# A change to a kernel

A Trainium2 kernel in Tile for eight cores. Each change is traced through the code before it is run; then its result is given, and at the end why.

## The inputs

From the reference program:

~~~python
kernel_name = 'mk_adj_resnorm_d1_adj_r2_d9d0b1'
_drawn_inputs = setup_float32
def setup_float32(seed: int=0):
    np.random.seed(seed)
    _w = jnp.asarray
    def _rec_inputs():
        import jax
        import jax.numpy as jnp
        _gk = jax.random.key(0)
        x = -0.0005207 + 1.001 * jax.random.normal(jax.random.fold_in(_gk, 1), (8192, 128), jnp.float32)
        _a = jax.random.bernoulli(jax.random.fold_in(_gk, 2), 0.000488281, (8192, 8192))
        _a = jnp.logical_or(_a, jnp.swapaxes(_a, -1, -2))
        _a = jnp.logical_or(_a, jnp.eye(8192, dtype=bool))
        _af = _a.astype(jnp.float32)
        adj = _af
        return (x, adj)
    x, adj = _rec_inputs()
    def _L0_gnn_setup():
        import jax, jax.numpy as jnp
        import numpy as np
        NEG_INF = -9000000000000000.0
        NEG_SLOPE = 0.2
        key = jax.random.key(0)
        k1, k2, k3, k4 = jax.random.split(key, 4)
        N, d_in, d_out = (4096, 128, 128)
        x = jax.random.normal(k1, (N, d_in), dtype=jnp.float32)
        adj = jax.random.randint(k2, (N, N), 0, 2).astype(jnp.float32)
        W = jax.random.normal(k3, (d_in, d_out), dtype=jnp.float32) * (1.0 / np.sqrt(d_in))
        a = jax.random.normal(k4, (2 * d_out,), dtype=jnp.float32) * (1.0 / np.sqrt(2 * d_out))
        return {'x': x, 'adj': adj, 'W': W, 'a': a}
    _L0_gnn_all = _L0_gnn_setup()
    _L0_gnn_in = {k: v for k, v in _L0_gnn_all.items() if k in ('W', 'a')}
    del _L0_gnn_all
    return {'x': x, 'adj': adj, 'L0_gnn_W': _L0_gnn_in['W'], 'L0_gnn_a': _L0_gnn_in['a']}
def setup_float32(seed=0):
    import zlib
    import numpy as np
    out = dict(_drawn_inputs(seed))
    spreads = {}
    factors = {}
    for name, (base, spread) in spreads.items():
        noise = np.random.default_rng([zlib.crc32(name.encode()), seed]).standard_normal(out[name].shape)
        drawn = base * np.exp(spread * noise) if base else spread * noise
        out[name] = jnp.asarray(drawn.astype(out[name].dtype))
    for name, factor in factors.items():
        out[name] = (out[name] * factor).astype(out[name].dtype)
    return out
def setup_inputs():
    return {k: jnp.asarray(v).astype(jnp.bfloat16) for k, v in setup_float32(0).items()}
~~~

## The kernel

This version passes the check below.

~~~python
from concourse import bass, mybir
from concourse.libnrt import PhysicalAddress, get_dma_mask_from_physical, logical_to_physical_core_id
BF = mybir.dt.bfloat16
F32 = mybir.dt.float32
Alu = mybir.AluOpType
Act = mybir.ActivationFunctionType
AX = mybir.AxisListType
ENG = mybir.EngineType
D = 128
R = 1024
RT = R // 128
U = 32
NP = 4
PC = 2
NO = RT // PC
LIM = 40.0
LOGK = -40.0
TCLIP = 100.0
SMIN = -LIM - 0.625
def input_shard_spec():
    return {"adj": (("core_a", "core_b", "hbm"), None), "x": (("core_a", "core_b", "hbm"), None)}
def kernel(tc, ins, outs):
    nc = tc.nc
    x, adj, W, a = ins["x"], ins["adj"], ins["L0_gnn_W"], ins["L0_gnn_a"]
    out = outs[0]
    SYNC = mybir.DependencyInfo(mybir.DependencyClass.Sync, mybir.DependencyReason.DATA)
    order, nb = [], 0
    for c in range(16):
        order.append((0, c))
        if c not in (9, 12):
            order.append((1, nb))
            nb += 1
    order += [(1, c) for c in range(nb, 16)]
    QPOS = 31
    POOL_UNITS = {0, 4, 6, 9, 11, 13, 17}
    PLAN = (
        "T0 G0 T1 S0 W1 T2 G1 P1 M1 W0 T3 W2 T4 W3 S4 M2 G2 T5 M3 W5 W4 M0 G3 T6 D0 T7 S6 M5 W7 V0 T8 G4 W6 "
        "M4 T9 W8 T10 S9 M7 G5 A0 T11 W9 W10 M6 S11 P2 G6 M8 M10 G7 A1 T12 W11 M9 W12 T13 G8 M12 S13 G9 T14 "
        "A2 T15 W13 M11 W14 T16 W15 M14 W16 T17 A3 M15 S17 G10 V1 P3 T18 M13 W18 W17 M16 G11 A4 M18 G12 T19 "
        "A5 T20 M17 W19 T21 W20 M19 W21 T22 M20 W22 M21 G13 T23 A6 T24 W23 T25 M22 W24 M23 W25 G14 M24 V2 T26 "
        "T27 W26 M25 A7 W27 M26 G15 T28 T29 M27 W28 W29 M28 E0 T30 T31 W30 Q0 M29 H0 W31 R0 "
    )
    NBUF = 13
    with (
        tc.sbuf_pool(name="const", bufs=1) as cp,
        tc.sbuf_pool(name="adjp", bufs=NBUF) as ap_,
        tc.sbuf_pool(name="work", bufs=3) as wp,
        tc.psum_pool(name="psum", bufs=1) as pp,
        tc.manual_schedule(),
    ):
        def const(name, shape, dtype=F32):
            return cp.tile(shape, dtype, name=name)
        x_own = const("x_own", [128, RT, D], BF)
        w_sb = const("w_sb", [128, D], BF)
        a_sb = const("a_sb", [128, 2, D], BF)
        ident = const("ident", [128, 128], BF)
        ident_f = const("ident_f", [128, 128])
        zero = const("zero", [128, 512], BF)
        eps = const("eps", [128, 1])
        ones = const("ones", [128, 1], BF)
        smin = const("smin", [128, 2])
        logk = const("logk", [128, 1])
        prod = const("prod", [128, 2, D])
        wa = const("wa", [128, 2])
        wa4 = const("wa4", [128, 4], BF)
        wlo = const("wlo", [128, 2])
        wsb = const("wsb", [128, 2, 128], BF)
        wmean = const("wmean", [128, 1])
        wc = const("wc", [128, D], BF)
        xT = [const(f"xT{al}", [128, 2, 64, 4], BF) for al in range(2)]
        xTn = [xT[n // 4][:].rearrange("d h q t -> d (h q t)")[:, n % 4 * 128:n % 4 * 128 + 128] for n in range(RT)]
        xTo = [xT[al][:].rearrange("d h q t -> d t (h q)") for al in range(2)]
        xw_own = [const(f"xw_own{k}", [128, 2, D], BF) for k in range(NP)]
        xw = const("xw", [128, NP, 8, 2, D], BF)
        c_own = const("c_own", [128, RT])
        bt = const("bt", [128, 8, 2, RT])
        b_col, tcol = bt[:, :, 0, :], bt[:, :, 1, :]
        bt_own = const("bt_own", [128, 2, RT])
        bo, t_own = bt_own[:, 0, :], bt_own[:, 1, :]
        s_own = const("s_own", [128, RT])
        ts0 = const("ts0", [128, RT, 4])
        rb = const("rb", [128, 2, 2, 256], BF)
        adjd = const("adjd", [128, RT], BF)
        ro = const("ro", [128, RT])
        wo = const("wo", [128, RT])
        nod = const("nod", [128, RT])
        dfix = const("dfix", [128, RT])
        dg = const("dg", [128, RT, 128], BF)
        rec = const("rec", [128, D + 1])
        every = const("every", [128, 8, RT, D], BF)
        y_all = const("y_all", [128, RT, D], BF)
        xc = const("xc", [128, RT, D])
        xs = const("xs", [128, RT])
        xm = const("xm", [128, RT])
        zs = const("zs", [128, RT, 2, 64])
        v = const("v", [128, RT, D])
        s_cl = [zs[:, 0:4].rearrange("p t h q -> p (t h q)"), v[:, 0:4].rearrange("p t d -> p (t d)")]
        vj = const("vj", [128, PC, D], BF)
        ss = const("ss", [128, RT])
        tclip = const("tclip", [128, RT])
        sq = const("sq", [128, 8, RT])
        okp = const("okp", [128, 1])
        okb = const("okb", [128, 1], BF)
        cnt = const("cnt", [1, 1], mybir.dt.int32)
        rstd = const("rstd", [128, RT])
        rs = const("rs", [128, RT])
        nc.sync.dma_start(out=x_own[:].rearrange("p (a t) d -> p a t d", a=2), in_=x[:, :].rearrange("(a p t) d -> p a t d", a=2, t=4))
        nc.scalar.dma_start(out=w_sb[:], in_=W[:, :])
        nc.sync.dma_start(out=a_sb[:], in_=a[:].rearrange("(o k d) -> o k d", o=1, k=2).to_broadcast([128, 2, D]))
        adj_v = adj[:, :].rearrange("(a p t) (r k j) -> p a t k r j", a=2, t=4, r=8, k=NP)
        adj_t = []
        def load_adj(after=None, part=None):
            u = len(adj_t) - (part == 1)
            if part != 1:
                adj_t.append(ap_.tile([128, 4, 2, 256], BF, name="at"))
            at = adj_t[u]
            al, c = order[u]
            k, r = c // 4, c % 4 * 2
            i = slice(0, 2) if part is None else slice(part, part + 1)
            ld = nc.sync.dma_start(out=at[:, :, i], in_=adj_v[:, al, :, k, r:r + 2, :][:, :, i])
            if after is not None:
                tc.add_manual_dep(ld.ins, after.ins.name, SYNC, reason="behind the exchange")
        for _ in range(2):
            load_adj()
        load_adj(part=0)
        pid = nc.sync.partition_id()
        nc.gpsimd.memset(ident[:], 1.0)
        nc.gpsimd.affine_select(out=ident[:], in_=ident[:], pattern=[[-1, 128]], compare_op=Alu.is_equal,
                                fill=0.0, base=0, channel_multiplier=1)
        nc.vector.memset(zero[:], 0.0)
        nc.vector.memset(logk[:], LOGK)
        nc.vector.memset(smin[:, 0:1], -SMIN)
        nc.vector.memset(smin[:, 1:2], LOGK - 0.8 * SMIN)
        nc.vector.memset(eps[:], 1e-5)
        nc.vector.memset(ones[:], 1.0)
        nc.vector.tensor_copy(ident_f[:], ident[:])
        y_every = nc.dram_tensor("y_every", [128, 8, RT * D], BF)
        ccm = tc.collective(replica_groups=[list(range(8))], shared_outs=[bt[:], xw[:], every[:], y_every[:]], sems=2 + NP + NO)
        cc = ccm.__enter__()
        PT = [pp.tile([128, 2, 1024], BF, name=f"pt{i}") for i in range(3)]
        def pt_bf(i):
            return PT[i % 3][:].rearrange("p h (e t q) -> p h e t q", e=4, t=4)
        def pt_f32(i):
            return PT[i % 3][:].bitcast(F32)
        zT = [pp.tile([128, 512], F32, name=f"zT{al}") for al in range(2)]
        sc = zT[1][:, 256:256 + RT * 4].rearrange("p (n k) -> p n k", k=4)
        for _ in range(6):
            nc.tensor.matmul(zT[1][:, :], zero[:, 0:128], zero[:], start=True, stop=True)
        nc.vector.tensor_tensor(prod[:], a_sb[:], w_sb[:].rearrange("p (o d) -> p o d", o=1).to_broadcast([128, 2, D]),
                                Alu.mult)
        nc.vector.tensor_reduce(out=wa[:], in_=prod[:], axis=AX.X, op=Alu.add)
        ptx = [PT[h][:].rearrange("p a (k r) -> p a k r", r=128) for h in range(2)]
        for h in range(2):
            for k in range(4):
                nc.tensor.transpose(ptx[h][:, 0, k, :], x_own[:, h * 4 + k, :], ident[:])
        nc.scalar.activation(vj[:, 0, :], w_sb[:], Act.Copy, accum_out=wmean[:])
        nc.vector.tensor_copy(xTo[0], ptx[0][:, 0, 0:4])
        nc.scalar.copy(xTo[1], ptx[1][:, 0, 0:4])
        nc.gpsimd.tensor_copy(wa4[:, 0:2], wa[:])
        nc.gpsimd.tensor_tensor(wlo[:], wa[:], wa4[:, 0:2], Alu.subtract)
        nc.gpsimd.tensor_copy(wa4[:, 2:4], wlo[:])
        nc.scalar.mul(wmean[:], wmean[:], -1.0 / D)
        nc.scalar.activation(wc[:], w_sb[:], Act.Identity, bias=wmean[:])
        for n in range(RT):
            nc.tensor.matmul(sc[:, n, :], xTn[n], wa4[:], start=True, stop=True)
        for k in range(2):
            nc.vector.tensor_scalar(wsb[:, k, :], zero[:, 0:128], wa4[:, 2 * k:2 * k + 1], None, Alu.add)
        nc.vector.tensor_copy(ts0[:], sc)
        t_inst = nc.vector.tensor_tensor(t_own, ts0[:, :, 1], ts0[:, :, 3], Alu.add)
        nc.vector.tensor_scalar(tclip[:], t_own, TCLIP, -TCLIP, Alu.min, Alu.max)
        nc.scalar.activation(bo, tclip[:], Act.Exp, bias=logk[:], scale=0.8)
        nc.scalar.activation(c_own[:], tclip[:], Act.Exp, scale=0.2)
        pw = pt_f32(0).rearrange("p a (n d) -> p a n d", d=D)
        sbc = [zT[0][:], pt_f32(2)[:, 0, :]]
        def pw_of(n):
            return zT[1][:, n * 128:(n + 1) * 128] if n < 2 else pw[:, n // 4, n % 4, :]
        def mm_xw(n):
            nc.tensor.matmul(pw_of(n), xTn[n], wc[:], start=True, stop=True)
        mm_xw(0)
        mm_xw(1)
        for al in range(2):
            for h in range(2):
                for k in range(2):
                    nc.tensor.matmul(sbc[al][:, h * 256:(h + 1) * 256], wsb[:, k, :],
                                     xT[al][:, h].rearrange("d q t -> d t q"),
                                     start=k == 0, stop=k == 1)
        for n in range(2, RT):
            mm_xw(n)
        def evac_xw(k, engine):
            c = c_own[:, 2 * k:2 * k + 2]
            if k == 1:
                pass
            elif engine is nc.vector:
                nc.vector.tensor_copy(xw_own[k][:, :, D - 1], c)
            else:
                nc.scalar.copy(xw_own[k][:, :, D - 1], c)
            for e in range(2):
                n = 2 * k + e
                src, dst = pw_of(n)[:, 0:D - 1], xw_own[k][:, e, 0:D - 1]
                if engine is nc.vector:
                    last = nc.vector.tensor_scalar(dst, src, c[:, e:e + 1], None, Alu.mult)
                else:
                    last = nc.scalar.activation(dst, src, Act.Copy, scale=c[:, e:e + 1])
            return last
        nc.scalar.activation(s_cl[0], sbc[0], Act.Relu, bias=smin[:, 0:1])
        e_inst = evac_xw(0, nc.vector)
        nc.vector.tensor_scalar(s_cl[1], sbc[1], SMIN, None, Alu.max)
        inc = cc.remote_dma_broadcast_einops(
            bt[:].rearrange("p r i n -> p r (i n)"), bt_own[:].rearrange("p i n -> p (i n)"), remote_sem=cc.sems[0],
            repeat="R p f -> S p R f")
        def send_xw(k):
            inc = cc.remote_dma_broadcast_einops(
                xw[:, k].rearrange("p r e d -> p r (e d)"), xw_own[k][:].rearrange("p n d -> p (n d)"),
                remote_sem=cc.sems[1 + k], repeat="R p f -> S p R f")
            cc.wait_inc(cc.sems[1 + k], inc, acquire=[xw[:, k]])
        send_xw(0)
        cc.wait_inc(cc.sems[0], inc, acquire=[bt[:]])
        for al in range(2):
            rba = rb[:, al].rearrange("p h f -> p (h f)")
            nc.scalar.activation(rba, s_cl[al], Act.Exp, bias=(smin[:, 1:2], logk[:])[al], scale=-0.8)
        for k in range(1, NP):
            evac_xw(k, nc.scalar)
        nc.gpsimd.tensor_copy(rec[:, 0:D - 1], ident_f[:, 0:D - 1])
        nc.gpsimd.tensor_scalar(rec[:, D - 1:D], ident_f[:, D - 1:D], 1.0, None, Alu.subtract)
        nc.gpsimd.tensor_copy(rec[:, D:D + 1], ident_f[:, D - 1:D])
        def scores():
            nc.vector.tensor_tensor(s_own[:], ts0[:, :, 0], ts0[:, :, 2], Alu.add)
            nc.vector.tensor_scalar(wo[:], s_own[:], SMIN, None, Alu.max)
        def diagonal():
            nc.vector.tensor_scalar(nod[:], adjd[:], 0.0, None, Alu.is_le)
            nc.vector.tensor_tensor(wo[:], bo, ro[:], Alu.max)
            nc.vector.tensor_tensor(dfix[:], wo[:], nod[:], Alu.mult)
        def in_range():
            nc.vector.tensor_tensor(sq[:], tcol, tcol, Alu.mult)
            nc.vector.tensor_scalar(sq[:], sq[:], LIM * LIM, None, Alu.is_le)
            nc.vector.tensor_reduce(out=okp[:], in_=sq[:], axis=AX.XY, op=Alu.min)
            nc.vector.tensor_copy(okb[:], okp[:])
        def diag_matrix(n):
            nc.scalar.activation(dg[:, n, :], ident[:], Act.Copy, scale=dfix[:, n:n + 1])
        def row_sum(t):
            nc.scalar.activation(xc[:, t, :], x_own[:, t, :], Act.Copy, accum_out=xs[:, t:t + 1])
        def center(t):
            nc.scalar.activation(xc[:, t, :], x_own[:, t, :], Act.Identity, bias=xm[:, t:t + 1])
        def scores_r():
            nc.scalar.activation(ro[:], wo[:], Act.Exp, bias=logk[:], scale=-0.8)
        def load_diagonal():
            nc.sync.dma_start(
                out=adjd[:], in_=adj[:, :].flatten()[bass.ds(pid * R, R, 8 * R + 1)].rearrange("(n p) -> p n", n=RT))
        jobs = {"D": [load_diagonal], "V": [scores, diagonal, in_range],
                "A": [lambda: [row_sum(t) for t in range(4)], lambda: [row_sum(t) for t in range(4, 8)],
                      lambda: [scores_r(), nc.scalar.mul(xm[:], xs[:], -1.0 / D)],
                      lambda: [center(t) for t in range(4)],
                      lambda: [diag_matrix(n) for n in range(4)], lambda: [diag_matrix(n) for n in range(4, 8)],
                      lambda: [center(t) for t in range(4, 8)],
                      lambda: nc.scalar.activation(rs[:, 0:1], eps[:], Act.Sqrt)]}
        pts, pTs, gts = {}, {}, {}
        def tile_of(c, e):
            return c // 4, c % 4 * 2 + e // 2, e % 2
        def slot(u):
            return u + 1 + (u > QPOS)
        def stage_tr(u):
            at = adj_t[u]
            pt = pt_bf(slot(u))
            for e in range(4):
                for t in range(4):
                    for h in range(2):
                        q = slice(h * 64, (h + 1) * 64)
                        nc.tensor.transpose(pt[:, h, e, t, :], at[q, t, e // 2, e % 2 * 128:e % 2 * 128 + 128], ident[q, q])
            pts[u] = pt
        def stage_g(c):
            gt = wp.tile([128, 2, 2, 4, 256], BF, name="gt", bufs=7)
            gts[c] = gt
            for e in range(4):
                k, r, e2 = tile_of(c, e)
                n = 2 * k + e2
                nc.vector.tensor_scalar(gt[:, :, :, e, :].rearrange("p a h f -> p (a h) f"),
                                        rb[:].rearrange("p a h f -> p (a h) f"), b_col[:, r, n:n + 1], None, Alu.max)
        avs = {}
        def stage_sign(u):
            avs[u] = wp.tile([128, 2048], BF, name="av", bufs=2)
            nc.scalar.activation(avs[u][:], pts[u].rearrange("p h e t q -> p (h e t q)"), Act.Sign)
        def stage_ew(u):
            al, c = order[u]
            if u == U - 1:
                pTs[u] = wp.tile([128, 2, 4, 256], BF, name="pT", bufs=7)
                for part in range(2):
                    f = lambda ap: ap.rearrange("p h e r -> p (h e) r")[:, :, part * 128:part * 128 + 128]
                    pt = pts[u].rearrange("p h e t q -> p (h e) (t q)")[:, :, part * 128:part * 128 + 128]
                    nc.vector.tensor_tensor(f(pTs[u][:]), pt, f(gts[c][:, al]), Alu.min)
                return
            pTs[u] = wp.tile([128, 2, 4, 256], BF, name="pT", bufs=7)
            g = gts[c][:, al].rearrange("p h e r -> p (h e r)")
            o = pTs[u][:].rearrange("p h e r -> p (h e r)")
            if u in POOL_UNITS:
                nc.gpsimd.tensor_tensor(o, avs[u][:], g, Alu.mult)
            else:
                nc.vector.tensor_tensor(o, pts[u].rearrange("p h e t q -> p (h e t q)"), g, Alu.min)
        done = [0, 0]
        def stage_mm(u, part=None):
            al, c = order[u]
            for e in range(4):
                k, r, e2 = tile_of(c, e)
                w, f = (256, 0) if part is None else (128, 256 * part)
                p = pTs[u][:, :, e, f // 2:f // 2 + w].rearrange("p h (t q) -> p t h q", q=64)
                nc.tensor.matmul(zT[al if part is None else part][:, f:f + 2 * w], xw[:, k, r, e2, :], p,
                                 start=(part == 0 and u == U - 2 or not done[al]) and e == 0,
                                 stop=(part is not None and u == U - 1 or done[al] == (15, 13)[al]) and e == 3,
                                 skip_group_check=part is not None)
            if part == 0:
                return
            done[al] += 1
            if done[al] == 13:
                for n in range(4 * al, 4 * al + 4):
                    h, q0 = n % 4 // 2, n % 2 * 32
                    z = zT[al][:].rearrange("d (t h q) -> d t h q", h=2, q=64)
                    nc.tensor.matmul(
                        z[:, :, h, q0:q0 + 32], xw_own[n // 2][:, n % 2, :], dg[:, n, :].rearrange("k (q t) -> k t q", t=4),
                        start=False, stop=False, skip_group_check=True)
        out_v = out[:, :].rearrange("(r a p t) d -> p a r t d", r=8, a=2, t=4)
        def project(t0, n, slot):
            ph = pt_f32(slot).rearrange("p a (b d) -> p (a b) d", d=1024 // n)
            for k in range(n):
                nc.tensor.matmul(ph[:, k, 0:D + 1], zs[:, t0 + k, :, :].rearrange("p h q -> p (h q)"), rec[:], start=True, stop=True)
            return ph
        def residual(t0, n, ph):
            nc.vector.reciprocal(rs[:, t0:t0 + n], ph[:, :, D])
            for k in range(n):
                t = t0 + k
                nc.vector.scalar_tensor_tensor(v[:, t, :], ph[:, k, 0:D], rs[:, t:t + 1], xc[:, t, :], Alu.mult, Alu.add)
                nc.scalar.activation(vj[:, k % PC, :], v[:, t, :], Act.Square, accum_out=ss[:, t:t + 1])
            ts_ = slice(t0, t0 + n)
            nc.scalar.activation(rstd[:, ts_], ss[:, ts_], Act.Sqrt, bias=eps[:], scale=1.0 / D)
        def finish(t0, n, engine):
            ts_ = slice(t0, t0 + n)
            nc.vector.reciprocal(rstd[:, ts_], rstd[:, ts_])
            for t in range(t0, t0 + n):
                engine.tensor_scalar(y_all[:, t, :], v[:, t, :], rstd[:, t:t + 1], None, Alu.mult)
        def to_rank0(cs):
            for arm in tc.SwitchCoreId([ENG.Pool, ENG.SP]):
                rank = arm.logical % 8
                first = arm.logical - rank
                node = arm.node_id_4
                dst = logical_to_physical_core_id(first, node)
                for c in cs:
                    ts_ = slice(c * PC, (c + 1) * PC)
                    al, t0 = c * PC // 4, c * PC % 4
                    sem = cc.sems[1 + NP + c]
                    if rank:
                        pa = PhysicalAddress.from_phys(dst, node_id=node)
                        cc.remote_dma(every[:, rank, ts_, :], y_all[:, ts_, :], remote_sem=sem, pid=pa.pnc, routing_id=pa.rid,
                                      dma_engine_mask=get_dma_mask_from_physical(int(arm) % 128, dst))
                    else:
                        inc = sum(bin(get_dma_mask_from_physical(logical_to_physical_core_id(first + r, node), dst)).count("1")
                                  for r in range(1, 8))
                        cc.wait_inc(sem, inc, acquire=[every[:, 1:8, ts_, :]])
                        nc.sync.dma_start(out=out_v[:, al, 0, t0:t0 + PC, :], in_=y_all[:, ts_, :])
                        nc.sync.dma_start(out=out_v[:, al, 1:8, t0:t0 + PC, :], in_=every[:, 1:8, ts_, :])
        load_adj(after=t_inst, part=1)
        def first_evac(_):
            nc.scalar.copy(zs[:, 0:4].rearrange("p t h q -> p (t h q)"), zT[0][:])
        def first_project(_):
            first.append(project(0, 4, QPOS + 2))
            cn = pt_f32(QPOS + 2)[0:1, 0, 200:201]
            nc.tensor.matmul(cn, okb[:], ones[:], start=True, stop=True)
            nc.vector.tensor_copy(cnt[:], cn)
        def first_residual(_):
            residual(0, 4, first[0])
        def second_evac(_):
            nc.scalar.copy(zs4, zT[1][:, 0:256])
        zs4 = zs[:, 4:6].rearrange("p t h q -> p (t h q)")
        first = []
        started = 0
        for op in PLAN.split():
            kind, i = op[0], int(op[1:])
            if kind == "T":
                stage_tr(i)
                for _ in range((2, 0, 4)[i] if i < 3 else 0):
                    nc.tensor.matmul(zT[1][:], zero[:, 0:128], zero[:], start=True, stop=True)
                started = i + 1
                while len(adj_t) < min(U, 8 if i < 2 else started + NBUF - 1):
                    load_adj()
            elif kind == "P":
                if i == 1:
                    nc.vector.tensor_copy(xw_own[1][:, :, D - 1], c_own[:, 2:4])
                send_xw(i)
            elif kind in jobs:
                jobs[kind][i]()
            else:
                {"G": stage_g, "S": stage_sign, "W": stage_ew, "M": stage_mm, "E": first_evac, "Q": first_project,
                 "R": first_residual, "H": second_evac}[kind](i)
        finish(0, 4, nc.gpsimd)
        to_rank0([0, 1])
        for u in (U - 2, U - 1):
            for part in range(2):
                stage_mm(u, part)
        nc.vector.tensor_tensor(zs4, zT[0][:, 0:256], zs4, Alu.add)
        nc.scalar.copy(zs[:, 6:8].rearrange("p t h q -> p (t h q)"), zT[1][:, 256:512])
        ph2 = project(4, 2, slot(U - 2))
        ph3 = project(6, 2, slot(U - 1))
        residual(4, 2, ph2)
        residual(6, 2, ph3)
        finish(4, 2, nc.vector)
        to_rank0([2])
        finish(6, 2, nc.vector)
        to_rank0([3])
        safe = nc.values_load(cnt[0:1, 0:1], min_val=0, max_val=128)
        with tc.If(safe < 128):
            def flat(dtype):
                at = ap_.tile([128, 4, 2, 256], BF, name="at")
                return at[:].rearrange("p t r c -> p (t r c)").bitcast(dtype)[:, 0:1024]
            small = const("small", [128, 16])
            mx = const("mx", [128, 8])
            t_row = nc.dram_tensor("t_row", [8 * R], F32)
            for r in range(8):
                nc.gpsimd.dma_start(out=t_row[r * R:(r + 1) * R].rearrange("(n p) -> p n", p=128), in_=tcol[:, r, :])
            def chunk(n, ch):
                at, tr, pen = flat(BF), flat(F32), flat(F32)
                nc.gpsimd.dma_start(out=at, in_=adj[n * 128:(n + 1) * 128, ch * R:(ch + 1) * R])
                nc.gpsimd.dma_start(out=tr, in_=t_row[ch * R:(ch + 1) * R].rearrange("(o c) -> o c", o=1).to_broadcast([128, R]))
                nc.vector.tensor_scalar(pen, at, 0.0, -1e30, Alu.is_le, Alu.mult)
                return tr, pen
            def lrelu(dst, src):
                nc.vector.scalar_tensor_tensor(dst, src, 0.2, src, Alu.mult, Alu.max)
            for n in range(RT):
                s, t = s_own[:, n:n + 1], t_own[:, n:n + 1]
                neg_m, wd, u0, u1 = (small[:, i:i + 1] for i in range(4))
                for ch in range(8):
                    tr, pen = chunk(n, ch)
                    nc.vector.tensor_tensor(pen, pen, tr, Alu.add)
                    nc.vector.tensor_reduce(out=mx[:, ch:ch + 1], in_=pen, axis=AX.X, op=Alu.max)
                nc.vector.tensor_reduce(out=u0, in_=mx[:], axis=AX.X, op=Alu.max)
                nc.vector.tensor_tensor(u0, u0, t, Alu.max)
                nc.vector.tensor_tensor(u0, u0, s, Alu.add)
                lrelu(u1, u0)
                nc.vector.tensor_scalar(neg_m, u1, -1.0, None, Alu.mult)
                zf = zT[0]
                for ch in range(8):
                    tr, pen = chunk(n, ch)
                    z, l, p = flat(F32), flat(F32), flat(BF)
                    nc.vector.tensor_scalar(z, tr, s, None, Alu.add)
                    lrelu(l, z)
                    nc.vector.tensor_scalar(z, tr, TCLIP, -TCLIP, Alu.min, Alu.max)
                    nc.vector.scalar_tensor_tensor(l, z, -0.2, l, Alu.mult, Alu.add)
                    nc.vector.tensor_tensor(l, l, pen, Alu.add)
                    nc.scalar.activation(p, l, Act.Exp, bias=neg_m)
                    pt = PT[ch % 3][:].rearrange("p a (i r) -> p a i r", r=128)
                    for i in range(RT):
                        nc.tensor.transpose(pt[:, 0, i, :], p[:, i * 128:(i + 1) * 128], ident[:])
                    pTf = flat(BF)
                    nc.vector.tensor_copy(pTf, pt[:, 0].rearrange("p i r -> p (i r)"))
                    for i in range(RT):
                        nc.tensor.matmul(zf[:, 0:D], pTf[:, i * 128:(i + 1) * 128], xw[:, i // 2, ch, i % 2, :],
                                         start=ch == 0 and i == 0, stop=False)
                nc.vector.tensor_tensor(u0, s, t, Alu.add)
                lrelu(u1, u0)
                nc.vector.scalar_tensor_tensor(u1, tclip[:, n:n + 1], -0.2, u1, Alu.mult, Alu.add)
                nc.scalar.activation(wd, u1, Act.Exp, bias=neg_m)
                nc.vector.tensor_tensor(wd, wd, nod[:, n:n + 1], Alu.mult)
                nc.vector.tensor_scalar(dg[:, n, :], ident[:], wd, None, Alu.mult)
                nc.tensor.matmul(zf[:, 0:D], dg[:, n, :], xw_own[n // 2][:, n % 2, :], start=False, stop=True)
                h, xr = flat(F32)[:, 0:D], flat(BF)[:, 0:D]
                nc.gpsimd.dma_start(out=xr, in_=x[n * 128:(n + 1) * 128, :])
                nc.vector.reciprocal(u0, zf[:, D - 1:D])
                nc.vector.tensor_scalar(h[:, 0:D - 1], zf[:, 0:D - 1], u0, None, Alu.mult)
                nc.vector.tensor_reduce(out=u1, in_=h[:, 0:D - 1], axis=AX.X, op=Alu.add)
                nc.vector.tensor_scalar(h[:, D - 1:D], u1, -1.0, None, Alu.mult)
                nc.vector.tensor_tensor(h, h, xr, Alu.add)
                nc.vector.tensor_reduce(out=u0, in_=h, axis=AX.X, op=Alu.add)
                nc.vector.tensor_scalar(u0, u0, -1.0 / D, None, Alu.mult)
                nc.vector.tensor_scalar(h, h, u0, None, Alu.add)
                sqh = flat(F32)[:, 0:D]
                nc.vector.tensor_tensor(sqh, h, h, Alu.mult)
                nc.vector.tensor_reduce(out=u0, in_=sqh, axis=AX.X, op=Alu.add)
                nc.scalar.activation(u1, u0, Act.Sqrt, bias=eps[:], scale=1.0 / D)
                nc.vector.reciprocal(u0, u1)
                nc.vector.tensor_scalar(y_all[:, n, :], h, u0, None, Alu.mult)
            inc = cc.remote_dma_broadcast_einops(
                y_every[:], y_all[:].rearrange("p n d -> p (n d)"), remote_sem=cc.sems[1 + NP + NO], repeat="R p f -> S p R f")
            cc.wait_inc(cc.sems[1 + NP + NO], inc, acquire=[y_every[:]])
            nc.gpsimd.dma_start(out=out[:, :].rearrange("(r n p) d -> p r n d", r=8, p=128),
                              in_=y_every[:].rearrange("p r (n d) -> p r n d", n=RT))
        ccm.__exit__(None, None, None)
~~~

## The check

Each version is built for the chip and then run in the instruction-level simulator with its race detector on. The run must end, and the outputs must be finite and agree with the reference within bounds. A version can fail by a data race, a semaphore race, a deadlock, NaN or inf, wrong values, a read of memory that it has not written, or a refusal by the build. The simulator fills memory that was never written with NaN and refuses most reads of bytes that still belong to an earlier tile. Tile gives a tile its slot at its first write; tiles of one tag take their slots in the order in which the code first writes them, while other ready work may be reordered; a deadlock over slots is found when the kernel is built.

## Change 1, to the kernel above

~~~diff
--- before.py
+++ after.py
@@ -27,18 +27,18 @@
     order, nb = [], 0
     for c in range(16):
         order.append((0, c))
-        if c not in (9, 12):
+        if c not in (9, 14):
             order.append((1, nb))
             nb += 1
     order += [(1, c) for c in range(nb, 16)]
     QPOS = 31
-    POOL_UNITS = {0, 4, 6, 9, 11, 13, 17}
+    POOL_UNITS = {0, 1, 6, 9, 11, 13, 17, 19, 24, 26}
     PLAN = (
-        "T0 G0 T1 S0 W1 T2 G1 P1 M1 W0 T3 W2 T4 W3 S4 M2 G2 T5 M3 W5 W4 M0 G3 T6 D0 T7 S6 M5 W7 V0 T8 G4 W6 "
-        "M4 T9 W8 T10 S9 M7 G5 A0 T11 W9 W10 M6 S11 P2 G6 M8 M10 G7 A1 T12 W11 M9 W12 T13 G8 M12 S13 G9 T14 "
-        "A2 T15 W13 M11 W14 T16 W15 M14 W16 T17 A3 M15 S17 G10 V1 P3 T18 M13 W18 W17 M16 G11 A4 M18 G12 T19 "
-        "A5 T20 M17 W19 T21 W20 M19 W21 T22 M20 W22 M21 G13 T23 A6 T24 W23 T25 M22 W24 M23 W25 G14 M24 V2 T26 "
-        "T27 W26 M25 A7 W27 M26 G15 T28 T29 M27 W28 W29 M28 E0 T30 T31 W30 Q0 M29 H0 W31 R0 "
+        "T0 G0 T1 S0 G1 P1 T2 S1 W2 T3 W0 W3 M2 G2 T4 T5 M3 W4 W1 M0 W5 M4 G3 T6 D0 T7 S6 T8 V0 W7 M5 G4 W6 "
+        "T9 M7 S9 W8 T10 M1 G5 A0 T11 W9 M6 W10 P2 S11 M8 G6 M10 A1 G7 T12 W11 T13 W12 M9 S13 G8 T14 M12 A2 "
+        "W14 T15 W13 M11 W15 M14 G9 T16 A3 T17 W16 M15 S17 V1 P3 G10 T18 M16 W17 W18 M13 A4 G11 M18 T19 A5 "
+        "G12 T20 S19 M17 W20 T21 W19 T22 W21 M20 W22 M21 G13 T23 T24 W23 M19 S24 A6 G14 T25 M22 W24 W25 M23 "
+        "G15 V2 M25 T26 T27 S26 A7 M24 W27 T28 W26 M27 W28 T29 M28 W29 E0 T30 T31 W30 Q0 M29 M26 H0 W31 R0 "
     )
     NBUF = 13
     with (
@@ -367,6 +367,8 @@
             residual(0, 4, first[0])
         def second_evac(_):
             nc.scalar.copy(zs4, zT[1][:, 0:256])
+        finish(0, 4, nc.gpsimd)
+        to_rank0([0, 1])
         zs4 = zs[:, 4:6].rearrange("p t h q -> p (t h q)")
         first = []
         started = 0
~~~

### Trace

1. The diff by hunk.
 - The `order` line: `c not in (9, 12)` becomes `(9, 14)`. It moves which adjacency block each unit loads (tag `at`).
 - `POOL_UNITS`: unit 4 leaves; 1, 19, 24 and 26 join. It touches tag `av` (bufs 2) and the GpSimd multiply.
 - `PLAN`: a new order of the T, S, G, W, M, A, P and V operations. It touches the `PT` ring of 3, `gt` (bufs 7), `pT` (bufs 7), `zT` and the `at` slots.
 - Third code hunk: `finish(0, 4, nc.gpsimd)` and `to_rank0([0, 1])` are added just before `zs4 = ...`, ahead of the plan loop. It touches `rstd`, `v`, `y_all`, `every`, the output and `cc.sems[1 + NP + c]` for c = 0, 1. No line is removed there.

2. Order by hand. For c = 0..8, units 0..17 alternate (0,c),(1,c). c=9 gives u18=(0,9). c=10 gives u19=(0,10), u20=(1,9). Then u21=(0,11), u22=(1,10), u23=(0,12), u24=(1,11), u25=(0,13), u26=(1,12), u27=(0,14), u28=(0,15), u29=(1,13), u30=(1,14), u31=(1,15). That is 32 units, 16 per half, and the last two still belong to al = 1, as the tail with `part` expects.

3. Accumulation groups. Does `zT[0]` close before `E0`? The al = 0 units are 0,2,...,16,18,19,21,23,25,27,28. In the plan M19 and M23 precede M25, M27 and M28, so M28 is the sixteenth, sees `done[0] == 15`, and stops the group; E0 follows. For al = 1, the plan ends M29 then M26. M29 is the thirteenth, so the diagonal matmuls follow it with `stop=False`; M26 sees `done[1] == 13` and stops. `H0` then reads a closed group. The start flags fall on M2 and M3, each with `done` at 0. Counts agree.

4. `av` with bufs 2. S0, S1, then W0, W1, then S6. From there every S is followed by its own W before more than one other S: S9/W9, S11/W11, S13/W13, S17/W17, S19/W19, S24/W24, S26/W26. The pool units are exactly the S set. No more than two are live.

5. `PT` ring. `slot(u) = u + 1` for all units, since `QPOS` is 31. T3 uses slot 4, index 1, last held by T0, read by S0 earlier. T4 takes T1's tile after S1. T5 takes T2's after W2. T12 takes T9's after S9; T16 takes T13's after S13. T27 takes T24's after S24, and T29 takes T26's after S26. T30 and T31 follow W27 and W28. Each evacuation precedes the reuse.

6. `gt` and `pT`, bufs 7. G7 needs a free slot; W0 and W1, the readers of G0's tile, stand earlier. G8 needs a second free slot; W2 and W3, the readers of G1's tile, stand earlier. G14 needs a free slot, and units 14 and 15 (c = 7) are both earlier; G15 likewise, with W16 and W17 earlier. For `pT`, the writes run 2,0,3,4,1,5,7,6,8: M1 is late, but W1 holds only one of the seven slots, and M2, M3, M0 and M4 stand before W6, the eighth write. At the end W26 is followed by W28, W29, W30, W31 before or around M26, under seven. No slot cycle.

7. Exchange of `xw`. P1 precedes any unit with k = 1 (c = 4, M8 onward), P2 precedes M16 (c = 8), P3 precedes M23 (c = 12). `diagonal` in V1 still follows `scores_r` in A2, and A4 follows V1. These dependencies hold.

8. The added calls. What does `finish(0, 4, nc.gpsimd)` read at its new place? Its first line is `nc.vector.reciprocal(rstd[:, ts_], rstd[:, ts_])` with columns 0..3. Who writes `rstd[:, 0:4]` before it? The only non-self writer is the Sqrt activation at the end of `residual`: `nc.scalar.activation(rstd[:, ts_], ss[:, ts_], Act.Sqrt, ...)`. `residual(0, 4, ...)` is reached only through `R0`, the last item of `PLAN`, and the loop begins after the added lines. The setup above contains no memset of `rstd`; the tile comes from `const("rstd", [128, RT])`, an allocation without a write.

9. Could the dependency tracking or scheduling move the read behind the writer? The dependence is taken from code order: the reciprocal comes first and also writes `rstd`, so the later Sqrt is a write after it. Nothing lets a later writer feed an earlier read. The input of the reciprocal is therefore four columns per partition that nothing has written, on every core and every schedule.

10. The neighbouring operand. `v[:, 0:4]` is not unwritten: `s_cl[1]` aliases it and `nc.vector.tensor_scalar(s_cl[1], sbc[1], SMIN, None, Alu.max)` fills it. So the GpSimd multiplies would take clipped scores times a reciprocal of unwritten data into `y_all[:, 0:4]`. The fault sits in `rstd`.

11. What follows downstream. `to_rank0([0, 1])` sends those values to rank 0 and stores them. The original calls after the loop remain, so the semaphores for c = 0 and 1 are incremented and waited twice, and `every` is rewritten by other ranks while rank 0 may still read its first copy. No printed line has a sender wait for rank 0's output DMA. That is a possible race, and it comes later than the reciprocal.

12. Weighing. The reordering, the new order table and the pool set hold by count. The early `finish` reads `rstd[:, 0:4]` before any write, which is certain on every schedule and precedes the doubled remote sends. NaN in the output would be only the consequence of the same read; the doubled semaphore use is possible but later. Forecast: failure as a read of never-written memory.

Verdict before the run: it reads memory that it has not written, or goes out of bounds (chance of passing: 2 in 100).

### Result

The version read memory that it had not written, or went out of bounds.

~~~text
concourse.bass_interp.WorkerFailure: Worker process crashed during simulation: 1 (exit code 1), 2 (exit code 1), 3 (exit code 1), 4 (exit code 1), 5 (exit code 1), 6 (exit code 1), 7 (exit code 1), 8 (exit code 1)
Worker 1 raised RuntimeError: Attempt to read data for sbuf tensor rstd_159 (id: 57) accessed memory that's uninitialized
(The other workers' errors are in this exception's `raised`, and on stderr.)
~~~

## Trying a fix

Step 8 found it: the message's tensor `rstd_159` is `rstd`, and the added `finish(0, 4, nc.gpsimd)` before the loop is its early reader. All eight workers stop there. The calls after the loop already finish and send these columns, so the added pair, doubled sends included, must go.

~~~diff
--- before.py
+++ after.py
@@ -368,6 +368,4 @@
         def second_evac(_):
             nc.scalar.copy(zs4, zT[1][:, 0:256])
-        finish(0, 4, nc.gpsimd)
-        to_rank0([0, 1])
         zs4 = zs[:, 4:6].rearrange("p t h q -> p (t h q)")
         first = []
~~~

`R0` now writes `rstd[:, 0:4]` before the only `finish(0, 4, nc.gpsimd)`, and each semaphore of `to_rank0` is announced once. What remains is the new plan: `M28` closes `zT[0]` before `E0`, `M26` closes `zT[1]` before `H0`, and the `PT`, `gt`, `pT` and `av` rings release each slot before its next write. The risk left is a fault in that order that the early crash hid. Chance of passing: 92 in 100.

The patched version passed the check.

The pass confirms that the removed calls were the fault and that the new `order`, `POOL_UNITS` and `PLAN` hold together. The patched version is the kernel with the first hunk alone; its three edits were not tested one by one, and it was not run on a chip. The patch cures the fault and gives up only the early calls, which repeat those after the loop. "All eight workers stop there" overreads the message: eight crashed, but only worker 1's error is printed.

## Why change 1 failed

The deciding rule is the check's: a Vector instruction such as this reciprocal may not read memory never written. Dependences follow code order, so a writer that stands later in the code cannot feed an earlier read. Before the change, `finish(0, 4, nc.gpsimd)` stood only after the plan loop, behind `R0`, and that order protected it.

By the code, on a chip the early `to_rank0` would store outputs built from stale `rstd`, and the repeated call would send again into the same `every` slices, while no printed line makes a sender wait for rank 0's output DMA. The second store would normally overwrite the first, so lasting harm on a chip is not settled (not run).

The trace in hindsight. The forecast before the run was right, by the right cause. Step 8 decided it, and step 9 closed the escape through reordering. Step 6's conclusion holds by recount: the writes run 2, 0, 3, 4, 1, 5, 7, 6, 8, 9, 10, 11, and M1 stands before W9. Step 7 holds as well. Step 1 is false in "Third code hunk": the diff has two hunks, and the added calls are the second. Step 8 is false in "Its first line is": the first line of `finish` sets `ts_`, and the reciprocal is its first instruction; the conclusion holds. The pass of the patched version settles the doubts on the new `order`, `POOL_UNITS` and `PLAN` in the simulator. The doubled sends of step 11 are absent there, so no run tested them.

To carry over. When a call is placed ahead of a loop that is driven by a plan string, find for each buffer it reads the plan item that first writes it; an allocation such as `const(...)` writes nothing.
